# A change to a kernel

A Trainium2 kernel in raw Bass. Each change is traced through the code before it is run; then its result is given, and at the end why.

## The inputs

From the reference program:

~~~python
kernel_name = 'mk_seq_postln_d2_jaxref_r8_8b5587'
~~~

The reference program's inputs, by name, type and shape:

~~~text
L0_attn_x: float32 [16, 256, 128]
L0_attn_Wq: float32 [128, 128]
L0_attn_Wk: float32 [128, 128]
L0_attn_Wv: float32 [128, 128]
L0_attn_Eq: float32 [129, 8]
L0_attn_Ek: float32 [129, 8]
L0_attn_Ev: float32 [129, 8]
L0_ffn_Wqkv: float32 [6, 128, 3072]
L0_ffn_q_scale: float32 [6, 64]
L0_ffn_k_scale: float32 [6, 64]
L0_ffn_Wo: float32 [6, 1024, 128]
L0_ffn_ln_g: float32 [6, 128]
L0_ffn_ln_b: float32 [6, 128]
L0_ffn_W1: float32 [6, 128, 682]
L0_ffn_b1: float32 [6, 682]
L0_ffn_W2: float32 [6, 341, 128]
L0_ffn_b2: float32 [6, 128]
L1_attn_Wqkv: float32 [128, 384]
L1_attn_bqkv: float32 [384]
L1_attn_Wout: float32 [128, 128]
L1_attn_bout: float32 [128]
L1_ffn_gate_w: float32 [128, 8]
L1_ffn_w1: float32 [8, 128, 64]
L1_ffn_b1: float32 [8, 64]
L1_ffn_w2: float32 [8, 64, 128]
L1_ffn_b2: float32 [8, 128]
~~~

## The kernel

This version passes the check below. Parts that the changes do not touch are left out, as marked.

~~~python
from contextlib import ExitStack
import numpy as np
import concourse.bass as bass
from concourse import mybir
F32 = mybir.dt.float32
BF16 = mybir.dt.bfloat16
F32R = mybir.dt.float32r
ALU = mybir.AluOpType
ACT = mybir.ActivationFunctionType
AX = mybir.AxisListType
P = 128
B, S, D = 16, 256, 128
# ... lines 13 to 20 left out
NLB = P // LB
NG, GC = 4, P // 4
TABW = NREX - LB + 1
DEPTH, BH, BD, WIN = 6, 16, 64, 32
INNER = BH * BD
# ... lines 26 to 43 left out
    part, channel = p[:, None, None] // GC, p[:, None, None] % GC
# ... lines 45 to 52 left out
    half = np.arange(0, BD, 2, dtype=f)
# ... lines 54 to 81 left out
    for part, order in orders.items():
# ... lines 83 to 88 left out
    first, loop = count["first"], count["loop"]
    assert all(count["last"][r] == loop[r] - first[r] for r in range(banks))
    def fill(part, i, name):
        r, number = at[part][name]
        return r, (0 if part == "first" else i * loop[r] + first[r]) + number + 1
    return fill, lambda n: [n * c for c in loop]
def build_program(nc, T, out):
    ctx = ExitStack()
    with ctx:
        def sb(stack, name, shape, dt=F32):
            return stack.enter_context(nc.sbuf_tensor(name, shape, dt))
        def sem(name):
            return ctx.enter_context(nc.semaphore(name))
        def dram(name, shape):
            return nc.dram_tensor(name, shape, F32, kind="Internal")
        X = sb(ctx, "X", [P, NT, D])
        XR = sb(ctx, "XR", [P, NT, D])
        ident = sb(ctx, "ident", [P, P])
# ... lines 107 to 113 left out
        psum = ctx.enter_context(nc.psum_tensor("psum", [P, 8, 512], F32))
        bank = [psum[:, i, :] for i in range(8)]
# ... lines 116 to 120 left out
        with ExitStack() as st:
# ... lines 122 to 129 left out
            VW, YW = 8 * HD, 1 + 24 * HD
# ... lines 131 to 283 left out
                        def room(name):
                            r, number = ring_fill(part, b, name)
                            pe.wait_ge(ring_free[r], number)
                            return ring[r], ring_full[r]
                        def out_of(name):
                            r, number = ring_fill(part, b, name)
                            pe.wait_ge(ring_free[r], number + 1)
# ... lines 291 to 304 left out
                        def project_v():
                            r, full = room("v")
                            for t in range(LT):
                                last = nc.tensor.matmul(r[:, t * D:(t + 1) * D], xT[:, t * P:(t + 1) * P], wv[:, :],
                                                        start=(t == 0), stop=(t == 1), skip_group_check=True)
                            last.then_inc(full, 1)
# ... lines 311 to 451 left out
                        def take(name):
                            r, number = ring_fill(part, b, name)
                            act.wait_ge(ring_full[r], number)
                            return ring[r], ring_free[r]
# ... lines 456 to 533 left out
                        def take(name):
                            r, number = ring_fill(part, b, name)
                            dve.wait_ge(ring_full[r], number)
                            return ring[r], ring_free[r]
# ... lines 538 to 645 left out
        def layer_norm(tag, residual=None, load=None, keep=None, store=None):
            GT = 8
            with ExitStack() as st:
# ... lines 649 to 658 left out
                with nc.Block() as block:
# ... lines 660 to 670 left out
                    def _(dve):
# ... lines 672 to 689 left out
                        def normalise(n, u):
                            dve.wait_ge(rstd_ok, n + 1)
                            for j in range(GT):
                                t = X[:, bass.ds(n * GT + j, 1), :].rearrange("p a c -> p (a c)")
                                nc.vector.tensor_scalar(t, t, mv[:, u, j, 0:1], rstd[:, u, j:j + 1], ALU.subtract,
                                                        ALU.mult).then_inc(normed, 1)
# ... lines 696 to 716 left out
        with ExitStack() as st:
# ... lines 718 to 720 left out
            wo = sb(st, "b_wo", [P, INNER // P, D])
# ... lines 722 to 734 left out
            rot, qk = sb(st, "b_rot", [P, 2, 16, BD]), sb(st, "b_qk", [P, 2, 16, BD])
            NV, VR = 4, 4 * (BD + 1)
            v = sb(st, "b_v", [P, NV, 2, 4, BD + 1])
            v_win = sb(st, "b_v_win", [P, NV, QB, 4, BD + 1])
            qTs = sb(st, "b_qTs", [P, 4, P])
# ... lines 740 to 742 left out
            prT = sb(st, "b_prT", [P, 4, P])
            rs = sb(st, "b_rs", [P, 8])
            o = sb(st, "b_o", [P, 8, BD])
            oT = sb(st, "b_oT", [P, 4, P])
# ... lines 747 to 753 left out
            c_ld, wa_ld, ln_ld, w1_ld, w2_ld = sem("b_c_ld"), sem("b_wa_ld"), sem("b_ln_ld"), sem("b_w1_ld"), sem("b_w2_ld")
            wo_ld = [sem("b_wo_ld0"), sem("b_wo_ld1")]
# ... lines 756 to 758 left out
            floor_done, rn_done, t_done, rot_done, qk_done = (
                sem("b_floor_done"), sem("b_rn_done"), sem("b_t_done"), sem("b_rot_done"), sem("b_qk_done"))
# ... lines 761 to 769 stand in the diff
# ... lines 770 to 772 left out
            N_WA, N_LN, N_W1, N_W2 = 3, 2, 5, 3
            SEQ = 4
# ... lines 775 to 799 stand in the diff
            PIECES = (1, 0, 2)
            def piece(half, i):
                c = PIECES[i] * INNER + half * (INNER // 2)
                return slice(c, c + INNER // 2)
            with nc.Block() as block:
# ... lines 805 to 821 left out
                def _(dve):
                    for part in (xT_hi, xT_lo):
# ... lines 824 to 830 stand in the diff
            with nc.Block() as block:
                @block.sync
                def _(sp):
                    def load_projections(l):
                        sp.dma_start(wqkv[:, :], wqkv_d[l]).then_inc(wa_ld, 16)
                        for i, name in enumerate(("L0_ffn_q_scale", "L0_ffn_k_scale")):
                            sp.dma_start(qk_gain[:, i, :],
                                         T[name][bass.ds(l, 1), :].broadcast_to((P, BD))).then_inc(wa_ld, 16)
                    def load_wo(l, half):
                        ks = INNER // P // 2
                        rows = bass.ds(half * (INNER // 2), INNER // 2)
                        sp.dma_start(wo[:, half * ks:(half + 1) * ks, :],
                                     wo_d[l][rows, :].rearrange("(k p) c -> p k c", p=P)).then_inc(wo_ld[half], 16)
                    def load_norm(l):
                        for t, name in ((lng, "L0_ffn_ln_g"), (lnb, "L0_ffn_ln_b")):
                            sp.dma_start(t[:, :], T[name][bass.ds(l, 1), :].rearrange("a c -> c a"),
                                         allow_slow_non_contiguous=True).then_inc(ln_ld, 16)
                    def load_w1(l):
                        sp.dma_start(w1[:, :], T["L0_ffn_W1"][l]).then_inc(w1_ld, 16)
                        for part in range(2):
                            b1_d = T["L0_ffn_b1"][l][part * FF:(part + 1) * FF]
                            sp.dma_start(b1[:, 3 * part:3 * part + 2], b1_d[0:256].rearrange("(k p) -> p k", p=P),
                                         allow_slow_non_contiguous=True).then_inc(w1_ld, 16)
                            sp.dma_start(b1[0:FCH[2], 3 * part + 2:3 * part + 3],
                                         b1_d[256:FF].rearrange("(p k) -> p k", k=1),
                                         allow_slow_non_contiguous=True).then_inc(w1_ld, 16)
# ... lines 857 to 861 left out
# ... lines 862 to 868 stand in the diff
# ... lines 869 to 874 left out
                    def one_pass(l, b, x_follows=True, next_wo=False, rest=False, next_ffn=False):
# ... lines 876 to 881 left out
# ... lines 882 to 891 stand in the diff
# ... lines 892 to 930 left out
                def _(pool):
# ... lines 932 to 988 left out
# ... lines 989 to 1010 stand in the diff
                                    qk[:, s % 2, a * 8 + 2 * p:a * 8 + 2 * p + 2, :].rearrange("p h d -> p (h d)"),
                                    ident[:, :])
                            last.then_inc(full, 1)
                    def by_high(r, s, i, new_layer):
                        hg, ts = s % SEQ // 2, slice(s % 2 * P, s % 2 * P + P)
                        if new_layer is not None and s % 2 == 0:
                            pe.wait_ge(w_low, new_layer * 6 + (3 * hg + i + 1))
                        nc.tensor.matmul(r, xT_hi[:, ts], w_hi[:, piece(hg, i)], start=True, stop=False)
                        nc.tensor.matmul(r, xT_hi[:, ts], w_lo[:, piece(hg, i)], start=False, stop=False)
                    def by_low(r, s, i):
                        hg, ts = s % SEQ // 2, slice(s % 2 * P, s % 2 * P + P)
                        return nc.tensor.matmul(r, xT_lo[:, ts], w_hi[:, piece(hg, i)], start=False, stop=True)
                    def project_qk(part, n, s, m, before, new_layer):
# ... lines 1024 to 1029 left out
                        if s % SEQ == 0:
                            pe.wait_ge(lo_done, seq + 1)
# ... lines 1032 to 1053 stand in the diff
                                             start=True, stop=False, skip_group_check=True)
                        for p in range(4):
                            for c in range(QB):
                                for j in range(2):
                                    at, qs = slice(64 * j, 64 * j + 64), slice(WIN * c, WIN * (c + 1))
                                    keys = slice(t * P + WIN * c, t * P + WIN * (c + 2))
                                    last = nc.tensor.matmul(bank[3 + j][qs, p * 2 * WIN:(p + 1) * 2 * WIN],
# ... lines 1061 to 1099 stand in the diff
                                         start=True, stop=False, skip_group_check=True)
                        nc.tensor.matmul(r3[:, 1:2, half:D], shift_over[:, :], X[:, bass.ds(b * LT, 1), half:D],
# ... lines 1102 to 1109 left out
                    def through_w1(c0, c1):
                        for j, c in enumerate((c0, c1)):
                            w, k = FCH[c % 3], (c // 3) * FF + P * (c % 3)
# ... lines 1113 to 1119 stand in the diff
                        pe.wait_ge(gel_done, 3 * f + 2)
                        through_w1(5, 2)
                    def first_values(f):
                        pe.wait_ge(hid_done, 3 * f + 1)
                        through_w1(0, 1)
                    def ffn_output(f):
                        pe.wait_ge(hid_done, 3 * f + 3)
                        for t in range(LT):
                            for c in range(3):
                                w = FCH[c] + (c == 2)
                                last = nc.tensor.matmul(ffn_rows[:, t, :],
                                                        hid[0:w, c, t * P:(t + 1) * P], w2[0:w, c, :],
# ... lines 1132 to 1138 stand in the diff
                        for j in SLOTS[part]:
                            m = n * SEQ + j + 1
                            if part == "first" and j == -SEQ:
                                turn_x(0)
# ... lines 1143 to 1193 stand in the diff
                    one_pass("loop", DEPTH - 1, B - 2, x_follows=False)
# ... lines 1195 to 1212 stand in the diff
                            nc.scalar.copy(w_hi[:, piece(half, i)], wqkv[:, piece(half, i)]).then_inc(w_high, 1)
                    def turned_x(seq):
                        act.wait_ge(x_full, seq + 2)
# ... lines 1216 to 1227 stand in the diff
                            act.wait_ge(ss_done, m - 1)
# ... lines 1229 to 1248 stand in the diff
                        nc.scalar.activation(p2, p2, ACT.Exp).then_inc(exp_done, 1)
# ... lines 1250 to 1253 left out
                    def gated(f, c):
                        act.wait_ge(h_full, 3 * f + (1, 1, 2)[c])
# ... lines 1256 to 1262 stand in the diff
                        for j in SLOTS[part]:
                            m = n * SEQ + j + 1
                            if part == "first" and j == -SEQ:
                                turned_x(0)
                            if ok(j + 1):
                                exps(j + 1, m + 1)
# ... lines 1269 to 1284 stand in the diff
                                gated(f, 2)
                            if j % SEQ == SEQ - 1 and x_follows:
# ... lines 1287 to 1289 left out
                    high_parts(0, 0)
# ... lines 1291 to 1308 stand in the diff
                    one_pass("end", DEPTH - 1, B - 1, x_follows=False)
                    f = DEPTH * B - 1
                    turned_xn(f)
                    for c in range(3):
# ... lines 1313 to 1323 stand in the diff
                        g2 = lambda c: qk_gain[:, None, :, c].broadcast_to((P, LT, 2, BD if c == slice(0, BD) else BD // 2))
                        nc.vector.tensor_tensor(cosg[:, :, :, :], cos0[:, :, :, :], g2(slice(0, BD)), ALU.mult).then_inc(gains, 2)
# ... lines 1326 to 1335 stand in the diff
                        nc.vector.tensor_tensor(xT_lo[0:64, 0:S], r[0:64, 0:S], xT_hi[0:64, 0:S].bitcast(F32),
# ... lines 1337 to 1340 left out
                    def rotate(part, s, m):
# ... lines 1342 to 1351 left out
                        nc.vector.tensor_tensor(t24[:, :, :, hi], x4[:, :, :, lo], tab(sing, hi, BD // 2),
                                                ALU.mult).then_inc(t_done, 1)
                        if two_back:
                            dve.wait_ge(rn_done, m - 2)
                        nc.vector.tensor_reduce(ss[:, t, :], sq[:, :].rearrange("p (h d) -> p h d", d=BD), AX.X,
                                                ALU.add).then_inc(ss_done, 1)
# ... lines 1358 to 1365 left out
                    def less_maxima(s, m):
                        dve.wait_ge(mo_done, m)
# ... lines 1368 to 1382 stand in the diff
                            dve.wait_ge(rs_done, 2 * (m - 1) + half + 1)
# ... lines 1384 to 1392 stand in the diff
# ... lines 1393 to 1399 left out
                    def scale_x(f):
                        dve.wait_ge(rstd_done, f + 1)
# ... lines 1402 to 1408 stand in the diff
                        nc.vector.scalar_tensor_tensor(out=hid[0:w, c, :], in0=ffn_bank[0:w, at:at + S],
                                                       scalar=b1[0:w, c:c + 1], in1=gel[0:w, c, :], op0=ALU.add,
                                                       op1=ALU.mult).then_inc(hid_done, 1)
                    def ffn_residual(f, b):
# ... lines 1413 to 1419 stand in the diff
                        for j in SLOTS[part]:
                            m = n * SEQ + j + 1
                            if part == "first" and j == -SEQ:
# ... lines 1423 to 1450 stand in the diff
                    def before(b, k):
                        return (b - k) % B if isinstance(b, int) else b - k
# ... lines 1453 to 1460 stand in the diff
                        one_pass("loop", l, B - 2)
# ... lines 1462 to 1469 stand in the diff
                    one_pass("end", DEPTH - 1, B - 1, x_follows=False)
# ... lines 1471 to 1479 left out
        with ExitStack() as st:
# ... lines 1481 to 1498 left out
            oT = sb(st, "c_oT", [P, P])
# ... lines 1500 to 1581 left out
                        def room(name):
                            _, number = misc_fill(part, b, name)
                            pe.wait_ge(misc_free, number)
                            return misc
                        def out_of(name):
                            _, number = misc_fill(part, b, name)
                            pe.wait_ge(misc_free, number + 1)
# ... lines 1589 to 1659 left out
                        def turn_outputs(tile):
                            pe.wait_ge(o_ok, b * 4 + tile + 1)
                            r = room(("oT", tile))
                            nc.tensor.transpose(r[:, 0:P], o[:, :, :].rearrange("p h d -> p (h d)"),
                                                ident[:, :]).then_inc(misc_full, 1)
                        def project_out(tile):
                            out_of(("oT", tile))
# ... lines 1667 to 1706 left out
                        def take(name):
                            _, number = misc_fill(part, b, name)
                            act.wait_ge(misc_full, number)
# ... lines 1710 to 1761 left out
                        def take(name):
                            _, number = misc_fill(part, b, name)
                            dve.wait_ge(misc_full, number)
# ... lines 1765 to 1803 left out
                        def turned_outputs(tile):
                            take(("oT", tile))
                            nc.vector.tensor_copy(oT[:, :], misc[:, 0:P]).then_inc(misc_free, 1)
                        def residual(tile):
                            take(("w", tile))
                            xt = X[:, bass.ds(b * 2 * LT + tile, 1), :].rearrange("p a c -> p (a c)")
                            nc.vector.tensor_tensor(xt, misc[:, 0:D], xt, ALU.add).then_inc(misc_free, 1)
# ... lines 1811 to 2021 left out
                    def residual(n, q):
                        dve.wait_ge(o_full, n + 1)
                        xt = X[:, bass.ds(n * LT, LT), :].rearrange("p a c -> p (a c)")
                        nc.vector.tensor_tensor(xt, o_b[q][:, 0:LT * D], xt, ALU.add).then_inc(o_out, 1)
# ... lines 2026 to 2057 left out
~~~

## The check

Each version is built for the chip and then run in the instruction-level simulator with its race detector on. The run must end, and the outputs must be finite and agree with the reference within bounds. A version can fail by a data race, a semaphore race, a deadlock, NaN or inf, wrong values, a read of memory that it has not written, or a refusal by the build. The simulator fills memory that was never written with NaN and refuses most reads of bytes that still belong to an earlier tile.

## Change 1, to the kernel above

~~~diff
--- before.py
+++ after.py
@@ -761,9 +761,12 @@
             sc_full, mo_done, sub_done, exp_done = (sem("b_sc_full"), sem("b_mo_done"), sem("b_sub_done"),
                                                     sem("b_exp_done"))
             v_done, win_ld = sem("b_v_done"), [sem(f"b_win_ld{i}") for i in range(NV)]
-            rs_done, o_done, pv_done = sem("b_rs_done"), sem("b_o_done"), sem("b_pv_done")
-            ring_full = [sem(f"b_ring_full{i}") for i in range(3)]
-            ring_free = [sem(f"b_ring_free{i}") for i in range(3)]
+            rs_done, o_done = sem("b_rs_done"), [sem("b_o_done0"), sem("b_o_done1")]
+            q_full, k_full, v_full, oT_full, p_full, w_full = (
+                sem("b_q_full"), sem("b_k_full"), sem("b_v_full"), sem("b_oT_full"), sem("b_p_full"), sem("b_w_full"))
+            pv_full = [sem("b_pv_full0"), sem("b_pv_full1")]
+            q_out, k_out, oT_out, p_out, x_added = (
+                sem("b_q_out"), sem("b_k_out"), sem("b_oT_out"), sem("b_p_out"), sem("b_x_added"))
             x_ffn, st_done, mv_done, var_done, rstd_done, xn_done, xnT_done = (
                 sem("b_x_ffn"), sem("b_st_done"), sem("b_mv_done"), sem("b_var_done"), sem("b_rstd_done"),
                 sem("b_xn_done"), sem("b_xnT_done"))
@@ -775,25 +778,6 @@
             SLOTS = {"first": range(-SEQ, 0), "loop": range(SEQ), "end": range(SEQ)}
             def valid(part, step):
                 return {"first": step >= 0, "loop": True, "end": step < SEQ}[part]
-            def slot_fills(part, j):
-                fills = [("q", j + 2), ("k", j + 2), ("v", j + 4), ("oT", j), ("p", j + 1), ("w", j), ("o0", j + 1),
-                         ("o1", j + 1)]
-                return [f if valid(part, f[1]) else None for f in fills]
-            NR, SKIP = 3, (0, 5)
-            ring_at = {part: {} for part in SLOTS}
-            ring_count = {part: [0] * NR for part in SLOTS}
-            for part in SLOTS:
-                for j in SLOTS[part]:
-                    fills = slot_fills(part, j)
-                    for i, f in enumerate(fills):
-                        if f is not None:
-                            r = ((j % SEQ) * len(fills) + i + ((j % SEQ, i) >= SKIP)) % NR
-                            ring_at[part][f] = (r, ring_count[part][r])
-                            ring_count[part][r] += 1
-            RF, RL = ring_count["first"], ring_count["loop"]
-            def ring_fill(part, n, name):
-                i, number = ring_at[part][name]
-                return i, (0 if part == "first" else n * RL[i] + RF[i]) + (number + 1)
             WIN_DMAS = (8, 10)
             def windows_loaded(engine, s, seqs):
                 engine.wait_ge(win_ld[s % NV], seqs * (16 * WIN_DMAS[s % 2]))
@@ -824,7 +808,7 @@
                         nc.vector.memset(part[64:128, 0:1].bitcast(F32), 0.0)
                     dve.wait_ge(c_ld, 96)
                     nc.vector.tensor_copy(masks_bf[:, :, :], masks0[:, :, :])
-            ring = [bank[i] for i in (2, 5, 6)]
+            bank_a, bank_b, bank_c = bank[2], bank[5], bank[6]
             scored = psum[:, 3:5, 0:8 * WIN]
             ffn_bank = bank[7]
             ffn_rows = ffn_bank[:, 0:S].rearrange("p (t c) -> p t c", t=LT)
@@ -862,7 +846,7 @@
                     def windows(n, s):
                         m = n * SEQ + s + 1
                         sp.wait_ge(v_done, m)
-                        sp.wait_ge(pv_done, m)
+                        sp.wait_ge(pv_full[1], m)
                         for j in range(2):
                             rows = slice(64 * j, 64 * j + WIN), slice(64 * j + WIN, 64 * j + 2 * WIN)
                             if s % 2:
@@ -882,10 +866,10 @@
                         for s in range(SEQ):
                             windows(n + 1, s)
                             if next_wo and s == 1:
-                                sp.wait_ge(pv_done, n * SEQ + NV + 3)
+                                sp.wait_ge(pv_full[1], n * SEQ + NV + 3)
                                 load_wo(l + 1, 0)
                             if rest and s == 0:
-                                sp.wait_ge(pv_done, n * SEQ + NV + 1)
+                                sp.wait_ge(pv_full[1], n * SEQ + NV + 1)
                                 load_wo(l, 1)
                             if next_ffn and s == 0:
                                 sp.wait_ge(x_ffn, n + (B - 1))
@@ -989,22 +973,19 @@
                     deviations(DEPTH * B - 1)
                 @block.tensor
                 def _(pe):
-                    def room(part, n, name):
-                        i, number = ring_fill(part, n, name)
-                        pe.wait_ge(ring_free[i], number)
-                        return ring[i], ring_full[i]
-                    def out_of(part, n, name):
-                        i, number = ring_fill(part, n, name)
-                        pe.wait_ge(ring_free[i], number + 1)
                     def turn_x(seq):
                         pe.wait_ge(x_copied, 16 * (seq + 1))
                         for t in range(LT):
                             last = nc.tensor.transpose(bank[0][:, t * P:(t + 1) * P], xcur[:, t, :], ident[:, :])
                         last.then_inc(x_full, 1)
-                    def turn_qk(part, n, s, m):
-                        pe.wait_ge(qk_done, m)
-                        for a, name in enumerate("qk"):
-                            r, full = room(part, n, (name, s))
+                    def turn_qk(s, m):
+                        for a, (r, full) in enumerate(((bank_a, q_full), (bank_b, k_full))):
+                            if not isinstance(m, int) or m > 2:
+                                pe.wait_ge(o_done[a], m - 2)
+                            elif m == 2:
+                                pe.wait_ge((q_out, k_out)[a], m - 1)
+                            if a == 0:
+                                pe.wait_ge(qk_done, m)
                             for p in range(4):
                                 last = nc.tensor.transpose(
                                     r[:, p * P:(p + 1) * P],
@@ -1032,22 +1013,35 @@
                         by_low(bank[1], s, 0)
                         by_high(bank[0], s, 1, new_layer)
                         by_low(bank[0], s, 1).then_inc(qk_full, 1)
-                    def project_v(part, n, s, new_layer):
-                        r, full = room(part, n, ("v", s))
-                        by_high(r, s, 2, new_layer)
-                        by_low(r, s, 2).then_inc(full, 1)
-                    def turn_probs(part, n, s, m):
+                    def project_v(s, m, new_layer):
+                        if not isinstance(m, int) or m > 5:
+                            pe.wait_ge(x_added, m - 5)
+                        elif m > 1:
+                            pe.wait_ge(v_done, m - 1)
+                        by_high(bank_c, s, 2, new_layer)
+                        by_low(bank_c, s, 2).then_inc(v_full, 1)
+                    def turn_outputs(m, queries):
+                        if queries:
+                            pe.wait_ge(q_out, m + 2)
+                        pe.wait_ge(o_done[1], m)
+                        for p in range(4):
+                            last = nc.tensor.transpose(
+                                bank_a[:, p * P:(p + 1) * P],
+                                o[:, 2 * p:2 * p + 2, :].rearrange("p h d -> p (h d)"), ident[:, :])
+                        last.then_inc(oT_full, 1)
+                    def turn_probs(s, m, keys):
+                        if keys:
+                            pe.wait_ge(k_out, m + 1)
                         pe.wait_ge(exp_done, m)
-                        r, full = room(part, n, ("p", s))
                         for p in range(4):
-                            last = nc.tensor.transpose(r[:, p * P:(p + 1) * P],
+                            last = nc.tensor.transpose(bank_b[:, p * P:(p + 1) * P],
                                                        pr[:, s % 2, p, :, :].rearrange("p a j -> p (a j)"),
                                                        ident[:, :])
-                        last.then_inc(full, 1)
-                    def scores(part, n, s):
+                        last.then_inc(p_full, 1)
+                    def scores(s, m):
                         t = s % 2
-                        out_of(part, n, ("q", s))
-                        out_of(part, n, ("k", s))
+                        pe.wait_ge(q_out, m)
+                        pe.wait_ge(k_out, m)
                         for j in range(2):
                             nc.tensor.matmul(bank[3 + j][:, 0:8 * WIN].rearrange("p (h j) -> p h j", h=4),
                                              ident_bf[:, :], masks_bf[:, t:t + 1, :].broadcast_to((P, 4, 2 * WIN)),
@@ -1061,39 +1055,33 @@
                                                             qTs[at, p, qs], kT[at, p, keys],
                                                             start=False, stop=(p == 3), skip_group_check=True)
                         last.then_inc(sc_full, 1)
-                    def outputs_wait(part, n, s):
-                        out_of(part, n, ("p", s))
-                        windows_loaded(pe, s, n + s // SEQ + 1)
-                        return [room(part, n, (f"o{j}", s)) for j in range(2)]
-                    def outputs(s, r):
+                    def through_wo(n, s, m, values, follows, new_wo):
+                        if new_wo is not None and s % 2 == 0:
+                            pe.wait_ge(wo_ld[s // 2], 16 * (new_wo + 1))
+                        if values:
+                            pe.wait_ge(v_done, m + 4)
+                        else:
+                            pe.wait_ge(x_added, m - 1)
+                        pe.wait_ge(oT_out, m)
+                        for p in range(4):
+                            if p == 3 and follows:
+                                windows_loaded(pe, s + 1, n + (s + 1) // SEQ + 1)
+                                pe.wait_ge(p_out, m + 1)
+                            last = nc.tensor.matmul(bank_c[:, 0:D], oT[:, p, :], wo[:, 4 * (s % SEQ // 2) + p, :],
+                                                    start=(p == 0), stop=(p == 3))
+                        last.then_inc(w_full, 1)
+                    def outputs(s):
                         for p in range(4):
                             for c in range(QB):
-                                for j in range(2):
+                                for j, r in enumerate((bank_a, bank_b)):
                                     at, qs = slice(64 * j, 64 * j + 64), slice(WIN * c, WIN * (c + 1))
-                                    last = nc.tensor.matmul(r[j][0][qs, p * (BD + 1):(p + 1) * (BD + 1)],
+                                    last = nc.tensor.matmul(r[qs, p * (BD + 1):(p + 1) * (BD + 1)],
                                                             prT[at, p, qs], v_win[at, s % NV, c, p, :],
                                                             start=(p == 0), stop=(p == 3), skip_group_check=True)
                                     if p == 3 and c == QB - 1:
-                                        last.then_inc(r[j][1], 1)
-                    def turn_outputs(part, n, s, m):
-                        pe.wait_ge(o_done, 2 * m)
-                        r, full = room(part, n, ("oT", s))
-                        for p in range(4):
-                            last = nc.tensor.transpose(
-                                r[:, p * P:(p + 1) * P],
-                                o[:, 2 * p:2 * p + 2, :].rearrange("p h d -> p (h d)"), ident[:, :])
-                        last.then_inc(full, 1)
-                    def through_wo(part, n, s, new_wo):
-                        if new_wo is not None and s % 2 == 0:
-                            pe.wait_ge(wo_ld[s // 2], 16 * (new_wo + 1))
-                        out_of(part, n, ("oT", s))
-                        r, full = room(part, n, ("w", s))
-                        for p in range(4):
-                            last = nc.tensor.matmul(r[:, 0:D], oT[:, p, :], wo[:, 4 * (s % SEQ // 2) + p, :],
-                                                    start=(p == 0), stop=(p == 3))
-                        last.then_inc(full, 1)
-                    def shift_x(part, f, b):
-                        out_of(part, f, ("w", SEQ - 1))
+                                        last.then_inc(pv_full[j], 1)
+                    def shift_x(f, b):
+                        pe.wait_ge(x_added, f * SEQ + SEQ)
                         pe.wait_ge(x_ffn, f + B)
                         r3, half = ffn_rows, D // 2
                         nc.tensor.matmul(r3[:, :, half:D], shift_in[:, :], X[:, bass.ds(b * LT, LT), half:D],
@@ -1113,7 +1101,9 @@
                             last = nc.tensor.matmul(ffn_bank[0:w, j * S:(j + 1) * S], w1[:, k:k + w], xnT[:, :],
                                                     start=(j == 0), stop=(j == 1), skip_group_check=True)
                         last.then_inc(h_full, 1)
-                    def first_gates(f):
+                    def first_gates(f, new_ffn):
+                        if new_ffn is not None:
+                            pe.wait_ge(w1_ld, (new_ffn + 1) * (16 * N_W1))
                         pe.wait_ge(xnT_done, f + 1)
                         through_w1(3, 4)
                     def last_gate_and_value(f):
@@ -1132,7 +1122,8 @@
                                                         start=(t == 0 and c == 0), stop=(t == 1 and c == 2),
                                                         skip_group_check=True)
                         last.then_inc(y_full, 1)
-                    def one_pass(part, l, b, x_follows=True, ffn=True, output=True, new_layer=None, new_wo=None):
+                    def one_pass(part, l, b, x_follows=True, ffn=True, output=True, new_layer=None, new_wo=None,
+                                 new_ffn=None):
                         ok = lambda step: valid(part, step)
                         n = l * B + b
                         f = n - 1
@@ -1143,51 +1134,50 @@
                             if ok(j + 4):
                                 project_qk(part, n, j + 4, m + 4, ok(j + 3), new_layer)
                             if ok(j + 2):
-                                turn_qk(part, n, j + 2, m + 2)
+                                turn_qk(j + 2, m + 2)
                             if ok(j + 4):
-                                project_v(part, n, j + 4, new_layer)
+                                project_v(j + 4, m + 4, new_layer)
                             if j == 0 and output:
                                 ffn_output(n - 2)
                             if j == 2 and ffn:
-                                first_gates(f)
+                                first_gates(f, new_ffn)
                             if ok(j):
-                                turn_outputs(part, n, j, m)
+                                turn_outputs(m, ok(j + 2))
                             if ok(j + 1):
-                                turn_probs(part, n, j + 1, m + 1)
+                                turn_probs(j + 1, m + 1, ok(j + 2))
                             if ok(j + 2):
-                                scores(part, n, j + 2)
-                            if j == 2 and ffn:
-                                last_gate_and_value(f)
-                            if ok(j + 1):
-                                r = outputs_wait(part, n, j + 1)
-                            if ok(j):
-                                through_wo(part, n, j, new_wo)
+                                scores(j + 2, m + 2)
                             if j % SEQ == SEQ - 1 and x_follows:
                                 pe.wait_ge(t_done, m + 4)
                                 turn_x(n + (j + 5) // SEQ)
+                            if j == 2 and ffn:
+                                last_gate_and_value(f)
+                            if j == 3 and ffn:
+                                first_values(f)
+                            if ok(j):
+                                through_wo(n, j, m, ok(j + 4), ok(j + 1), new_wo)
+                            elif ok(j + 1):
+                                windows_loaded(pe, j + 1, n + (j + 1) // SEQ + 1)
+                                pe.wait_ge(p_out, m + 1)
                             if ok(j + 1):
-                                outputs(j + 1, r)
+                                outputs(j + 1)
                             if j == 0 and ffn:
-                                shift_x("loop", f, before(b))
+                                shift_x(f, before(b))
                             if j == 1 and ffn:
                                 turn_xn(f)
-                            if j == 3 and ffn:
-                                first_values(f)
                     def before(b):
                         return (b - 1) % B if isinstance(b, int) else b - 1
                     one_pass("first", 0, 0, ffn=False, output=False, new_layer=0)
                     one_pass("loop", 0, 0, ffn=False, output=False, new_wo=0)
-                    pe.wait_ge(w1_ld, 16 * N_W1)
+                    one_pass("loop", 0, 1, output=False, new_ffn=0)
                     pe.wait_ge(w2_ld, 16 * N_W2)
-                    one_pass("loop", 0, 1, output=False)
                     with pe.Fori(0, DEPTH - 1) as l:
                         with pe.Fori(2, B - 2) as b:
                             one_pass("loop", l, b)
                         one_pass("loop", l, B - 2)
                         one_pass("loop", l, B - 1, new_layer=l + 1)
                         one_pass("loop", l + 1, 0, new_wo=l + 1)
-                        pe.wait_ge(w1_ld, (l + 2) * (16 * N_W1))
-                        one_pass("loop", l + 1, 1)
+                        one_pass("loop", l + 1, 1, new_ffn=l + 1)
                         pe.wait_ge(w2_ld, (l + 2) * (16 * N_W2))
                     with pe.Fori(2, B - 2) as b:
                         one_pass("loop", DEPTH - 1, b)
@@ -1195,18 +1185,14 @@
                     one_pass("end", DEPTH - 1, B - 1, x_follows=False)
                     f = DEPTH * B - 1
                     ffn_output(f - 1)
-                    shift_x("end", f, B - 1)
+                    shift_x(f, B - 1)
                     turn_xn(f)
-                    first_gates(f)
+                    first_gates(f, None)
                     last_gate_and_value(f)
                     first_values(f)
                     ffn_output(f)
                 @block.scalar
                 def _(act):
-                    def take(part, n, name):
-                        i, number = ring_fill(part, n, name)
-                        act.wait_ge(ring_full[i], number)
-                        return ring[i], ring_free[i]
                     def high_parts(l, half):
                         act.wait_ge(wa_ld, (l + 1) * (16 * N_WA))
                         for i in range(3):
@@ -1216,12 +1202,12 @@
                         r = bank[0]
                         nc.scalar.copy(xT_hi[0:64, 0:S], r[0:64, 0:S])
                         nc.scalar.copy(xT_hi[64:128, 1:S], r[64:128, 0:S - 1]).then_inc(hi_done, 1)
-                    def turned_qk(part, n, s):
-                        r, free = take(part, n, ("q", s))
-                        nc.scalar.copy(qTs[:, :, :], r.rearrange("p (a i) -> p a i", a=4)).then_inc(free, 1)
-                        r, free = take(part, n, ("k", s))
+                    def turned_qk(s, m):
+                        act.wait_ge(q_full, m)
+                        nc.scalar.copy(qTs[:, :, :], bank_a.rearrange("p (a i) -> p a i", a=4)).then_inc(q_out, 1)
+                        act.wait_ge(k_full, m)
                         nc.scalar.copy(kT[:, :, WIN + s % 2 * P:WIN + s % 2 * P + P],
-                                       r.rearrange("p (a i) -> p a i", a=4)).then_inc(free, 1)
+                                       bank_b.rearrange("p (a i) -> p a i", a=4)).then_inc(k_out, 1)
                     def squares(m, before):
                         act.wait_ge(qk_full, m)
                         if before:
@@ -1229,20 +1215,18 @@
                         nc.scalar.activation(sq[:, :], psum[:, 0:2, :].rearrange("p a c -> p (a c)"),
                                              ACT.Square).then_inc(sq_done, 1)
                     def values(part, n, s, m):
-                        r, free = take(part, n, ("v", s))
+                        act.wait_ge(v_full, m)
                         if valid(part, s - NV):
                             for used in (s, s + 1) if s % 2 == 0 else (s,):
                                 windows_loaded(act, used, n + s // SEQ)
                         nc.scalar.copy(v[:, s % NV, :, :, 0:BD],
-                                       r.rearrange("p (a j d) -> p j a d", a=4, j=2)).then_inc(v_done, 1)
-                        act.wait_ge(v_done, m)
-                        act.sem_inc(free, 1)
-                    def turned_probs(part, n, s):
-                        r, free = take(part, n, ("p", s))
-                        nc.scalar.copy(prT[:, :, :], r.rearrange("p (a i) -> p a i", a=4)).then_inc(free, 1)
-                    def turned_outputs(part, n, s):
-                        r, free = take(part, n, ("oT", s))
-                        nc.scalar.copy(oT[:, :, :], r.rearrange("p (a i) -> p a i", a=4)).then_inc(free, 1)
+                                       bank_c.rearrange("p (a j d) -> p j a d", a=4, j=2)).then_inc(v_done, 1)
+                    def turned_probs(m):
+                        act.wait_ge(p_full, m)
+                        nc.scalar.copy(prT[:, :, :], bank_b.rearrange("p (a i) -> p a i", a=4)).then_inc(p_out, 1)
+                    def turned_outputs(m):
+                        act.wait_ge(oT_full, m)
+                        nc.scalar.copy(oT[:, :, :], bank_a.rearrange("p (a i) -> p a i", a=4)).then_inc(oT_out, 1)
                     def exps(s, m):
                         act.wait_ge(sub_done, m)
                         p2 = pr[:, s % 2, :, :, :].rearrange("p a j k -> p (a j k)")
@@ -1256,7 +1240,7 @@
                         w = FCH[c]
                         nc.scalar.activation(gel[0:w, c, :], ffn_bank[0:w, c % 2 * S:c % 2 * S + S], ACT.Gelu,
                                              bias=b1[0:w, 3 + c:4 + c]).then_inc(gel_done, 1)
-                    def one_pass(part, l, b, x_follows=True, ffn=True, last_front=False):
+                    def one_pass(part, l, b, x_follows=True, ffn=True, last_front=False, new_ffn=None):
                         ok = lambda step: valid(part, step)
                         n = l * B + b
                         f = n - 1
@@ -1269,16 +1253,20 @@
                             if ok(j + 4):
                                 squares(m + 4, before=ok(j + 3))
                             if ok(j + 2):
-                                turned_qk(part, n, j + 2)
+                                turned_qk(j + 2, m + 2)
                             if ok(j + 4):
                                 values(part, n, j + 4, m + 4)
+                            if j == 2 and new_ffn is not None:
+                                act.wait_ge(w1_ld, (new_ffn + 1) * (16 * N_W1))
                             if j == 2 and ffn:
                                 gated(f, 0)
                                 gated(f, 1)
                             if ok(j):
-                                turned_outputs(part, n, j)
+                                turned_outputs(m)
                             if ok(j + 1):
-                                turned_probs(part, n, j + 1)
+                                turned_probs(m + 1)
+                            if j == 1 and new_ffn is not None:
+                                act.wait_ge(ln_ld, (new_ffn + 1) * (16 * N_LN))
                             if j == 1 and ffn:
                                 turned_xn(f)
                             if j == 2 and ffn:
@@ -1291,18 +1279,14 @@
                     high_parts(0, 1)
                     one_pass("first", 0, 0, ffn=False)
                     one_pass("loop", 0, 0, ffn=False)
-                    act.wait_ge(ln_ld, 16 * N_LN)
-                    act.wait_ge(w1_ld, 16 * N_W1)
-                    one_pass("loop", 0, 1)
+                    one_pass("loop", 0, 1, new_ffn=0)
                     with act.Fori(0, DEPTH - 1) as l:
                         with act.Fori(2, B - 2) as b:
                             one_pass("loop", l, b)
                         one_pass("loop", l, B - 2, last_front=True)
                         one_pass("loop", l, B - 1)
                         one_pass("loop", l + 1, 0)
-                        act.wait_ge(ln_ld, (l + 2) * (16 * N_LN))
-                        act.wait_ge(w1_ld, (l + 2) * (16 * N_W1))
-                        one_pass("loop", l + 1, 1)
+                        one_pass("loop", l + 1, 1, new_ffn=l + 1)
                     with act.Fori(2, B - 2) as b:
                         one_pass("loop", DEPTH - 1, b)
                     one_pass("loop", DEPTH - 1, B - 2, x_follows=False)
@@ -1313,11 +1297,9 @@
                         gated(f, c)
                 @block.vector
                 def _(dve):
-                    for free in ring_free:
-                        dve.sem_inc(free, 1)
                     dve.sem_inc(x_full, 1)
                     dve.sem_inc(x_ffn, B)
-                    dve.sem_inc(pv_done, NV)
+                    dve.sem_inc(pv_full[1], NV)
                     lo, hi = slice(0, BD // 2), slice(BD // 2, BD)
                     def layer_gains(l):
                         dve.wait_ge(wa_ld, (l + 1) * (16 * N_WA))
@@ -1326,10 +1308,6 @@
                         nc.vector.tensor_tensor(sing[:, :, :, lo], sin0[:, :, :, lo], g2(hi), ALU.mult).then_inc(gains, 2)
                         nc.vector.tensor_tensor(sing[:, :, :, hi], sin0[:, :, :, hi], g2(lo), ALU.mult).then_inc(gains, 2)
                         dve.wait_ge(gains, l * 6 + 6)
-                    def take(part, n, name):
-                        i, number = ring_fill(part, n, name)
-                        dve.wait_ge(ring_full[i], number)
-                        return ring[i], ring_free[i]
                     def rest_of_x(seq):
                         dve.wait_ge(hi_done, seq + 1)
                         r = bank[0]
@@ -1368,15 +1346,13 @@
                         nc.vector.tensor_tensor(pr[:, s % 2, :, :, :].rearrange("p h a j -> p a h j"), by_head,
                                                 m_own[:, :, :, None].broadcast_to((P, 2, 4, 2 * WIN)),
                                                 ALU.subtract).then_inc(sub_done, 1)
-                    def residual(part, n, b, s):
-                        r, free = take(part, n, ("w", s))
+                    def residual(b, s, m):
+                        dve.wait_ge(w_full, m)
                         xt = X[:, bass.ds(b * LT + s % 2, 1), :].rearrange("p a c -> p (a c)")
-                        nc.vector.tensor_tensor(xt, r[:, 0:D], xt, ALU.add).then_inc(free, 1)
-                    def normalise(part, n, s, m):
-                        for half in range(2):
-                            r, free = take(part, n, (f"o{half}", s))
-                            if half:
-                                dve.sem_inc(pv_done, 1)
+                        nc.vector.tensor_tensor(xt, bank_c[:, 0:D], xt, ALU.add).then_inc(x_added, 1)
+                    def normalise(m):
+                        for half, r in enumerate((bank_a, bank_b)):
+                            dve.wait_ge(pv_full[half], m + NV * half)
                             r4 = r[:, 0:4 * (BD + 1)].rearrange("p (h d) -> p h d", h=4)
                             hs = slice(4 * half, 4 * half + 4)
                             nc.vector.reciprocal(rs[:, hs], r4[:, :, BD]).then_inc(rs_done, 1)
@@ -1384,9 +1360,7 @@
                             nc.vector.tensor_tensor(o[:, :, :].rearrange("p (q a) d -> p a q d", a=2)[:, half, :, :],
                                                     r4[:, :, 0:BD],
                                                     rs[:, hs, None].broadcast_to((P, 4, BD)),
-                                                    ALU.mult).then_inc(o_done, 1)
-                            dve.wait_ge(o_done, 2 * (m - 1) + half + 1)
-                            dve.sem_inc(free, 1)
+                                                    ALU.mult).then_inc(o_done[half], 1)
                     def statistics(f):
                         dve.wait_ge(shifted, f + 1)
                         nc.vector.memset(pause[:, :], 0.0)
@@ -1402,7 +1376,9 @@
                         for t in range(LT):
                             nc.vector.tensor_scalar(xn[:, t, :], ffn_rows[:, t, :], mv[:, t, 0:1],
                                                     frstd[:, t:t + 1], ALU.subtract, ALU.mult).then_inc(xn_done, 1)
-                    def gated(f, c):
+                    def gated(f, c, new_ffn=None):
+                        if new_ffn is not None:
+                            dve.wait_ge(w1_ld, (new_ffn + 1) * (16 * N_W1))
                         dve.wait_ge(gel_done, 3 * f + 3)
                         dve.wait_ge(h_full, 3 * f + (3, 3, 2)[c])
                         w, at = FCH[c], (0, S, S)[c]
@@ -1413,7 +1389,7 @@
                         dve.wait_ge(y_full, f + 1)
                         xt = X[:, bass.ds(b * LT, LT), :]
                         nc.vector.tensor_tensor(xt, ffn_rows, xt, ALU.add).then_inc(x_ffn, 1)
-                    def one_pass(part, l, b, x_follows=True, ffn=True, output=True):
+                    def one_pass(part, l, b, x_follows=True, ffn=True, output=True, new_ffn=None):
                         ok = lambda step: valid(part, step)
                         n = l * B + b
                         f = n - 1
@@ -1423,28 +1399,27 @@
                                 rest_of_x(0)
                             if ok(j + 4):
                                 rotate(part, j + 4, m + 4)
-                            if j == 0 and output:
-                                ffn_residual(n - 2, before(b, 2))
-                            if j == 1 and ffn:
-                                scale_x(f)
-                            if j == 3 and ffn:
-                                gated(f, 2)
-                            if ok(j):
-                                residual(part, n, b, j)
-                            if j % SEQ == SEQ - 1 and x_follows:
-                                rest_of_x(n + (j + 5) // SEQ)
                             if ok(j + 2):
                                 maxima(m + 2)
                             if ok(j + 4):
                                 floor_squares(j + 4, m + 4)
                             if ok(j + 2):
                                 less_maxima(j + 2, m + 2)
+                            if j == 0 and output:
+                                ffn_residual(n - 2, before(b, 2))
+                            if j == 1 and ffn:
+                                scale_x(f)
+                            if ok(j):
+                                residual(b, j, m)
+                            if j % SEQ == SEQ - 1 and x_follows:
+                                rest_of_x(n + (j + 5) // SEQ)
+                            if ok(j + 1):
+                                normalise(m + 1)
                             if j == 0 and ffn:
                                 statistics(f)
-                            if ok(j + 1):
-                                normalise(part, n, j + 1, m + 1)
-                            if j == 0 and ffn:
                                 moments(f)
+                            if j == 2 and ffn:
+                                gated(f, 2, new_ffn)
                             if j == 3 and ffn:
                                 gated(f, 0)
                                 gated(f, 1)
@@ -1453,8 +1428,7 @@
                     layer_gains(0)
                     one_pass("first", 0, 0, ffn=False, output=False)
                     one_pass("loop", 0, 0, ffn=False, output=False)
-                    dve.wait_ge(w1_ld, 16 * N_W1)
-                    one_pass("loop", 0, 1, output=False)
+                    one_pass("loop", 0, 1, output=False, new_ffn=0)
                     with dve.Fori(0, DEPTH - 1) as l:
                         with dve.Fori(2, B - 2) as b:
                             one_pass("loop", l, b)
@@ -1462,8 +1436,7 @@
                         layer_gains(l + 1)
                         one_pass("loop", l, B - 1)
                         one_pass("loop", l + 1, 0)
-                        dve.wait_ge(w1_ld, (l + 2) * (16 * N_W1))
-                        one_pass("loop", l + 1, 1)
+                        one_pass("loop", l + 1, 1, new_ffn=l + 1)
                     with dve.Fori(2, B - 2) as b:
                         one_pass("loop", DEPTH - 1, b)
                     one_pass("loop", DEPTH - 1, B - 2, x_follows=False)
~~~

### Trace

1. The hunks, in diff order.
   - Semaphores: ring_full, ring_free and pv_done go. Per-use pairs replace them: q/k/v/oT/p/w_full, pv_full[2], q/k/oT/p_out, x_added and o_done[2].
   - The ring table goes. bank_a=2, bank_b=5, bank_c=6.
   - SP waits pv_full[1] in windows and before both wo loads.
   - PE: turn_qk, project_v, turn_outputs, turn_probs, scores, through_wo, outputs and shift_x get new waits and fixed banks. w1_ld moves to slot 2, w2_ld to after pass (0,1), and turn_x and first_values ahead of through_wo.
   - ACT: fixed banks; the v_done self-wait goes; ln_ld and w1_ld move into slots 1 and 2.
   - DVE: the ring credits and o_done self-waits go. Maxima work moves ahead of residual, statistics go after normalise, and gated(f,2) moves to slot 2.

2. Bank_a order on PE per slot j (m=n*4+j+1) is q(m+2), oT(m), o0(m+1).
   - q(m+2) is called with m'=m+2 and waits `o_done[a], m - 2`, which is normalise(m) in DVE slot j-1.
   - oT(m) waits `q_out, m + 2`. o0(m+1) follows `oT_out, m` in through_wo.
   - First trips: m'=1 has no wait on an empty bank; m'=2 waits q_out>=1; at j=-1 no oT is written and scores waits q_out>=2 before o0(1); at j=0, m'=3 waits o_done[0]>=1.
   - Every handover of this bank has its wait.

3. Bank_b order is k(m+2), p(m+1), o1(m+1).
   - The waits are o_done[1]>=m, k_out>=m+2 (m'=m+1, `k_out, m + 1`) and `p_out, m + 1`.
   - At j=-1 the `elif ok(j + 1)` branch supplies p_out>=1 and the window wait `win_ld[0]` for one load. Closed.

4. Is the "end" part uncovered, where queries and keys are False (j=2)?
   - turn_outputs then has only `o_done[1], m`, while half 0's multiply read bank_a and wrote half of o.
   - That multiply comes earlier on DVE than half 1's. The skill's PSUM page calls the VectorE queue strict FIFO. The VectorE page's warning about stale reads concerns a reader on the same engine, and here the reader is PE. Half 1's multiply also sits behind the rs_done wait of a reciprocal issued after half 0's multiply.
   - turn_probs at j=2 writes bank_b after the same PE wait. Closed.

5. Bank_c order is v(m+4), w(m).
   - project_v with m'=m+4 waits x_added>=m-1, the residual of slot j-1.
   - m'=1 has no wait and m'=2..5 wait v_done>=m'-1. m'=5 is at j=0, before the first w, so v_done>=4 is right. m'=6 waits x_added>=1.
   - w(m) waits v_done>=m+4, or in "end" x_added>=m-1.
   - shift_x waits f*4+4, the last residual of sequence f. Closed.

6. Small tiles.
   - o: normalise(m+1) overwrites it after pv_full[0]>=m+1. That comes from outputs, behind turn_outputs(m) on PE, whose matmuls complete in program order by the skill's TensorE page. rs is covered too, since turn_outputs(m) waited o_done[1]>=m.
   - prT: p_full m+1 comes after outputs of m. oT: oT_full m comes after through_wo of m-1. qTs: q_full m' comes after scores of m'-1.
   - Banks 3 and 4: scores(m+2) follows turn_probs(m+1), which waited exp_done m+1 and hence sub_done.
   - Each reader finishes before the overwrite.

7. Does pv_full[1] mix increments?
   - DVE adds 4 at the start and PE adds 1 per step. PE's first addition needs exp_done, sub_done and so DVE, so the 4 comes first. SP's waits 1..4 are met by the 4; wait 5 needs PE's first; DVE waits m+4.
   - `last.then_inc(pv_full[j], 1)` for j=1 is the final matmul of outputs, so v_win is fully read.
   - load_wo(l+1,0) waits real count 4n+3: outputs(step 2), slot 1, after through_wo(1), the last reader of half 0. load_wo(l,1) waits 4n+1, after through_wo(3) of the previous pass. Both hold.

8. turn_x now precedes through_wo and writes bank 0. Has ACT finished squares(m+4)?
   - The oT_out wait no longer stands before it, but scores waited q_out>=m+2, and ACT issues squares(m+4) before turned_qk(m+2) on a FIFO queue. DVE's side is `t_done, m + 4`.
   - xT_hi is rewritten after x_full, behind project_v on PE. Closed.

9. FFN in bank 7.
   - Slot 2: first_gates gives h_full 3f+1, ACT does gated 0 and 1, last_gate waits gel_done 3f+2 and gives h_full 3f+2, and ACT does gated 2. DVE gated(f,2) at slot end waits gel_done 3f+3 and h_full 3f+2.
   - Slot 3: first_values waits hid_done 3f+1, available from slot 2, although PE now stalls there before w. A DVE gated(f,2) placed in slot 3 after residual would have closed a cycle; `if j == 2 and ffn: gated(f, 2, new_ffn)` avoids it.
   - hid_done order stays 2,0,1.

10. Slot cycle check, middle slot.
    - DVE rotate(m+4) needs project_qk. maxima(m+2) needs scores, which needs o_done m and x_added m-1 (slot j-1), exp_done m+1 (less_maxima, slot j-1) and ACT q_out/k_out, which follow squares(m+4).
    - residual(m) needs through_wo: v_done m+4, oT_out m and windows of step j+1, whose pv need is m-3.
    - rest_of_x in slot 3 needs ACT turned_x, which needs turned_probs and x_full, both ahead of w on PE. normalise(m+1) needs outputs. statistics needs shift_x after outputs, and shift_x needs ffn_residual, earlier in DVE's slot 0.
    - No printed cycle. Pool's body is left out; scale_x moved later in its slot, so it asks for rstd_done no earlier.

11. Moved load waits.
    - The passes (0,1) and (l+1,1) treat the new layer's first sequence. lng is read at slot 1 after ln_ld; w1 and b1 are read at slot 2 after w1_ld, with target l+2 loads.
    - ffn_output in pass (l+1,1) is still for layer l. The new w2 is read first in the following pass, after w2_ld. For layer 0, pass (0,1) has output=False.
    - statistics and moments are now adjacent. The body of moments is left out, though st_done and mv_done exist for that order.

12. Semaphores rise by seven; the full total cannot be formed. All matmul and copy shapes are as before, so operands stay legal.

13. No fault is found on the printed lines. The riskiest access is turn_outputs writing bank_a in the "end" part, closed by `pe.wait_ge(o_done[1], m)` with FIFO order on VectorE. Next is first_values before through_wo, closed by gated(f,2) in slot 2. The forecast is a pass, with some doubt left for the omitted Pool and moments code.

Verdict before the run: it passes the check (chance of passing: 86 in 100).

### Result

The version passed the check. It also gave the right result on a Trainium2 chip.

## Why change 1 passed

A near version failed with a data race:

~~~text
PsumBankConflict: PSUM bank conflict (core 0): PE WRITE(psum) and the earlier Activation READ(psum) both use PSUM bank 6, partitions 0-31, and nothing orders them: the earlier instruction is Activation instruction #969 and engine PE is only synchronized with Activation instructions through #968.
Prior Instruction I-9061 : ACT TensorCopy wait:S[b_v_full]>=1 out=[dt.float32@b_v_set:[[2080, 128], [65, 8], [1, 64]]] in=[dt.float32@psum_set+3072:[[4096, 128], [64, 2], [128, 4], [1, 64]]]  update:S[b_v_done]++1
[cut]
~~~

From that version to this one (the hunks that bear on the fault; 3 others are left out):

~~~diff
--- before.py
+++ after.py
@@ -1013,6 +1015,8 @@
                         by_low(bank[0], s, 1).then_inc(qk_full, 1)
                     def project_v(s, m, new_layer):
-                        if m > 5 if isinstance(m, int) else True:
+                        if not isinstance(m, int) or m > 5:
                             pe.wait_ge(x_added, m - 5)
+                        elif m > 1:
+                            pe.wait_ge(v_done, m - 1)
                         by_high(bank_c, s, 2, new_layer)
                         by_low(bank_c, s, 2).then_inc(v_full, 1)
~~~

The riskiest place is the hand-over of single banks at start-up. Before, `room` waited on a ring count for every fill. Now `bank_c` takes the values of each step directly, and `pe.wait_ge(x_added, m - 5)` can guard only from m=6, because no residual exists earlier.

For m=2 to 5 the line `pe.wait_ge(v_done, m - 1)` holds PE until Activation has copied the previous values out. From then on `through_wo` waits `v_done, m + 4`, and the next `project_v` waits for the residual.

The near version lacked that `elif`. Its message names an Activation copy waiting `b_v_full>=1`, reading bank 6 and incrementing `b_v_done`: the first `values` copy. The PE write is not identified by an instruction. It is likely `project_v` with m=2, which waited on neither `x_added` nor `v_done`. PE was ordered only through Activation #968, while the copy is #969.

The deciding rule comes from the message and the PSUM skill page: two engines on the same bank and quadrant must be ordered. Matching `elif m == 2` waits on `q_out` and `k_out` stand before the fills of banks 2 and 5, though `scores` with m=1 had already waited for the same counts; their absence alone was not run. The passing version also gave the right result on the chip.

The trace in hindsight. The forecast was right. Step 5 decided it: it took m'=2 to 5 through `v_done>=m'-1`, the wait whose absence fits the near version's conflict. Step 2 did the same for m'=2 on bank 2. The recount of semaphores agrees: 9 before, 16 now, a rise of seven. Step 10 left the Pool body open and step 11 the body of `moments`; the pass settles both for the simulator, and the chip run agrees on the result.

To carry over. When a ring's uniform free-count waits are replaced by waits on specific consumers, check the first fills, where the steady-state consumer has not yet run, and require each of them to be ordered after the previous reader of the bank.
